# A change to a kernel

A Trainium2 kernel in Tile for eight cores. Each change is traced through the code before it is run; then its result is given, and at the end why.

## The inputs

From the reference program:

~~~python
kernel_name = 'mk_prb_d1_jaxref_r4_cb0548'
~~~

The reference program's inputs, by name, type and shape, before any split over the cores:

~~~text
L0_attn_hidden_states: bfloat16 [2, 4096, 256]
L0_attn_W_in: bfloat16 [256, 1288]
L0_attn_conv_w: bfloat16 [768, 4]
L0_attn_conv_b: bfloat16 [768]
L0_attn_dt_bias: bfloat16 [8]
L0_attn_A_log: bfloat16 [8]
L0_attn_D: bfloat16 [8]
L0_attn_rms_w: bfloat16 [512]
L0_attn_W_out: bfloat16 [512, 256]
L0_attn_ln_g: bfloat16 [256]
L0_attn_ln_b: bfloat16 [256]
L0_ffn_weight: bfloat16 [256, 256]
L0_ffn_aux_weight1: bfloat16 [256, 256]
L0_ffn_aux_weight2: bfloat16 [256, 256]
L0_ffn_bias: bfloat16 [256]
~~~

## The kernel

This version passes the check below. Parts that the changes do not touch are left out, as marked.

~~~python
import numpy as np
import concourse.bass as bass
from concourse import mybir
from concourse.replica_groups import get_cc_xor_peer_info
F32 = mybir.dt.float32
BF16 = mybir.dt.bfloat16
ACT = mybir.ActivationFunctionType
ALU = mybir.AluOpType
ET = mybir.EngineType
PSUM = bass.MemoryType.PSUM
P = 128
NC = 8
T = P * NC
DM = 256
NH = 8
# ... lines 16 to 18 left out
def bc(ap, axis, n):
    return ap.unsqueeze(axis).to_broadcast(
        list(ap.shape[:axis]) + [n] + list(ap.shape[axis:])
    )
# ... lines 23 to 26 left out
def kernel(tc, ins, outs):
# ... lines 28 to 36 left out
    import contextlib
    with contextlib.ExitStack() as st:
        cp = st.enter_context(tc.sbuf_pool(name="cp", bufs=1))
        wk = st.enter_context(tc.sbuf_pool(name="wk", bufs=2))
        ps_big = st.enter_context(tc.psum_pool(name="ps_big", bufs=3))
        ps_st = st.enter_context(tc.psum_pool(name="ps_st", bufs=2))
        ps_sm = st.enter_context(tc.psum_pool(name="ps_sm", bufs=2))
        ps_ms = st.enter_context(tc.psum_pool(name="ps_ms", bufs=1))
        srecv = cp.tile([P, 3, 528], BF16, name="srecv")
        recv = cp.tile([P, 7, NC, DM], BF16, name="recv")
        nc.vector.memset(srecv[:], 0.0)
        cc = st.enter_context(
            tc.collective(
                replica_groups=[list(range(8))],
                shared_outs=[srecv[:], recv[:]],
                sems=1 + NC,
            )
        )
        pid = nc.sync.partition_id()
        x_sb = cp.tile([P, NC + 1, DM], BF16, name="x_sb")
        nc.vector.memset(x_sb[:, NC, :], 0.0)
        xv = hs[bass.ds(pid * T, T), :].rearrange("(c p) d -> p c d", p=P)
        nc.sync.dma_start(out=x_sb[:, 0:4, :], in_=xv[:, 0:4, :])
        nc.sync.dma_start(out=x_sb[:, 4:8, :], in_=xv[:, 4:8, :])
        hp_ = nc.sync.snap((pid * T + (2 * 4096 - 3)) % (2 * 4096))
        nc.sync.dma_start(out=x_sb[0:3, NC, :], in_=hs[bass.ds(hp_, 3), :])
        hmask = cp.tile([P, 1], F32, name="hmask")
        nc.sync.dma_start(out=hmask[0:3, :], in_=mask_tab[bass.ds(pid, 1), :].to_broadcast([3, 1]))
        alog = cp.tile([P, NH], BF16, name="alog")
        nc.scalar.dma_start(out=alog[:], in_=ins[pfx + "A_log"][:].unsqueeze(0).to_broadcast([P, NH]))
        dtb = cp.tile([P, NH], BF16, name="dtb")
        nc.scalar.dma_start(out=dtb[:], in_=ins[pfx + "dt_bias"][:].unsqueeze(0).to_broadcast([P, NH]))
        convw = cp.tile([P, 6, 2, 4], BF16, name="convw")
        cwv = ins[pfx + "conv_w"][:, :].rearrange("(t b c) k -> c t b k", b=2, c=64)
        for sh in range(2):
            nc.scalar.dma_start(out=convw[64 * sh:64 * sh + 64], in_=cwv)
        convb = cp.tile([P, 2], BF16, name="convb")
        nc.scalar.dma_start(out=convb[:], in_=ins[pfx + "conv_b"][512:768].rearrange("(t p) -> p t", p=P))
        w_sb = cp.tile([P, 2, 1288], BF16, name="w_sb")
        wv = w_in[:, :].rearrange("(k p) n -> p k n", p=P)
        nc.scalar.dma_start(out=w_sb[:, :, 512:1288], in_=wv[:, :, 512:1288])
        cbx = cp.tile([P, 512], BF16, name="cbx")
        nc.vector.memset(cbx[:], 0.0)
        nc.sync.dma_start(out=cbx[0:1, :], in_=ins[pfx + "conv_b"][0:512].unsqueeze(0))
        dsb = cp.tile([P, NH], BF16, name="dsb")
        nc.sync.dma_start(out=dsb[:], in_=ins[pfx + "D"][:].unsqueeze(0).to_broadcast([P, NH]))
        nc.sync.dma_start(out=w_sb[:, :, 0:512], in_=wv[:, :, 0:512])
        ffw = cp.tile([P, 3, 2, DM], BF16, name="ffw")
        for i, nm in enumerate(["L0_ffn_weight", "L0_ffn_aux_weight1", "L0_ffn_aux_weight2"]):
            nc.sync.dma_start(out=ffw[:, i], in_=ins[nm][:, :].rearrange("(k p) n -> p k n", p=P))
        wo_sb = cp.tile([P, 4, DM], BF16, name="wo_sb")
        nc.sync.dma_start(out=wo_sb[:], in_=ins[pfx + "W_out"][:, :].rearrange("(k p) n -> p k n", p=P))
        rmsw = cp.tile([P, 4], BF16, name="rmsw")
        nc.sync.dma_start(out=rmsw[:], in_=ins[pfx + "rms_w"][:].rearrange("(t p) -> p t", p=P))
        g_bc = cp.tile([P, DM], BF16, name="g_bc")
        nc.sync.dma_start(out=g_bc[:], in_=ins[pfx + "ln_g"][:].unsqueeze(0).to_broadcast([P, DM]))
        b_bc = cp.tile([P, DM], BF16, name="b_bc")
        nc.sync.dma_start(out=b_bc[:], in_=ins[pfx + "ln_b"][:].unsqueeze(0).to_broadcast([P, DM]))
        fbias = cp.tile([P, DM], BF16, name="fbias")
        nc.vector.memset(fbias[:], 0.0)
        nc.sync.dma_start(out=fbias[0:1, :], in_=ins["L0_ffn_bias"][:].unsqueeze(0))
        ones = cp.tile([P, P], BF16, name="ones")
        nc.vector.memset(ones[:], 1.0)
        ident = cp.tile([P, P], BF16, name="ident")
        nc.gpsimd.affine_select(out=ident[:], in_=ones[:], pattern=[[-1, P]], compare_op=ALU.is_equal,
                                fill=0.0, base=0, channel_multiplier=1)
        triu = cp.tile([P, P], BF16, name="triu")
        nc.gpsimd.affine_select(out=triu[:], in_=ones[:], pattern=[[1, P]], compare_op=ALU.is_ge,
                                fill=0.0, base=0, channel_multiplier=-1)
        slow = cp.tile([P, P], BF16, name="slow")
        nc.gpsimd.affine_select(out=slow[:], in_=ones[:], pattern=[[-1, P]], compare_op=ALU.is_gt,
                                fill=0.0, base=0, channel_multiplier=1)
        e0 = cp.tile([P, P], BF16, name="e0")
        nc.gpsimd.affine_select(out=e0[:], in_=ones[:], pattern=[[0, P]], compare_op=ALU.is_equal,
                                fill=0.0, base=0, channel_multiplier=1)
        inv512 = cp.tile([P, 1], BF16, name="inv512")
        nc.vector.memset(inv512[:], 1.0 / 512.0)
        epsc = cp.tile([P, 1], F32, name="epsc")
        nc.vector.memset(epsc[:], EPS)
        cdiag = cp.tile([P, 6, 2, 2, 64], BF16, name="cdiag")
        order = [4, 0, 1, 2, 3]
        for ts in (slice(4, 6), slice(0, 2), slice(2, 4)):
            for sh in range(2):
                pr = slice(64 * sh, 64 * sh + 64)
                nc.gpsimd.affine_select(
                    out=cdiag[pr, ts].rearrange("p t b k c -> p (t b k) c"),
                    in_=convw[pr, ts].rearrange("p t b (k two) -> p (t b k) two", two=2)[:, :, sh:sh + 1].to_broadcast([64, 8, 64]),
                    pattern=[[0, 8], [-1, 64]], compare_op=ALU.is_equal, fill=0.0, base=0, channel_multiplier=1)
        dident = cp.tile([P, NH, P], BF16, name="dident")
        warm = ps_ms.tile([P, 512], F32, name="warm", tag="ms")
        wrhs = cp.tile([P, 512], BF16, name="wrhs")
        nc.vector.memset(wrhs[:], 0.0)
# ... lines 129 to 136 stand in the diff
        nbias = cp.tile([P, NC + 1], F32, name="nbias")
        xn = cp.tile([P, NC + 1, DM], BF16, name="xn")
        xnT = cp.tile([P, 2, T], BF16, name="xnT")
        xnTh = cp.tile([P, 2, 4], BF16, name="xnTh")
        def ln_norm(eng, c):
            eng.tensor_scalar(out=xn[:, c, :], in0=x_sb[:, c, :], scalar1=mv[:, c, 0:1],
                              scalar2=rstd[:, c:c + 1], op0=ALU.subtract, op1=ALU.mult)
        def ln_stats(cs):
            for c in cs:
                nc.vector.bn_stats(out=st6[:, c, :], in_=x_sb[:, c, :])
            for c in cs:
                nc.vector.bn_aggr(out=mv[:, c, :], in_=st6[:, c, :])
        def ln_rstd(lo, hi):
            nc.scalar.activation(rstd[:, lo:hi], mv[:, lo:hi, 1], ACT.Ln, bias=epsc[:])
            nc.scalar.activation(rstd[:, lo:hi], rstd[:, lo:hi], ACT.Exp, scale=-0.5)
        def ln_apply(lo):
            hi = lo + 4
            nc.vector.scalar_tensor_tensor(out=nbias[:, lo:hi], in0=mv[:, lo:hi, 0], scalar=-1.0, in1=rstd[:, lo:hi],
                                           op0=ALU.mult, op1=ALU.mult)
            ln_norm(nc.vector, lo)
            ln_norm(nc.vector, lo + 1)
            ln_norm(nc.vector, lo + 3)
            nc.scalar.activation(xn[:, lo + 2, :], x_sb[:, lo + 2, :], ACT.Identity, bias=nbias[:, lo + 2:lo + 3],
                                 scale=rstd[:, lo + 2:lo + 3])
        def xn_transpose(hf):
            for k in range(2):
                pt = ps_sm.tile([P, 512], BF16, name="pt", tag="sm")
                for j in range(4):
                    nc.tensor.transpose(pt[:, j * P:(j + 1) * P], xn[:, hf * 4 + j, k * P:(k + 1) * P], ident[:])
                nc.scalar.copy(xnT[:, k, hf * 512:(hf + 1) * 512], pt[:])
        ln_stats([0, 1, 2, 3])
        ln_rstd(0, 4)
        ln_stats([4, 5])
        ln_apply(0)
        xn_transpose(0)
        ln_stats([6, 7, NC])
        ln_rstd(4, 9)
        nc.vector.tensor_mul(rstd[0:3, NC:NC + 1], rstd[0:3, NC:NC + 1], hmask[0:3, :])
        ln_apply(4)
        ln_norm(nc.vector, NC)
        aexp = cp.tile([P, NH], F32, name="aexp")
        nc.scalar.activation(aexp[:], alog[:], ACT.Exp)
        xn_transpose(1)
        pth = ps_sm.tile([P, 2, 4], BF16, name="pth", tag="sm")
        for k in range(2):
            nc.tensor.transpose(pth[:, k, :], xn[:, NC, k * P:(k + 1) * P], ident[:, 0:4])
        nc.vector.tensor_copy(xnTh[:], pth[:])
        pre = cp.tile([P, 6, T + 4], BF16, name="pre")
        act = cp.tile([P, 2, T], BF16, name="act")
        convbf = cp.tile([P, 2], F32, name="convbf")
        nc.vector.tensor_copy(convbf[:], convb[:])
        def pre_proj(hf, t):
            pp = ps_big.tile([P, 512], F32, name="pp", tag="big")
            for k in range(2):
# ... lines 191 to 197 stand in the diff
                for sh in range(2):
                    nc.sync.dma_start(out=stk[64 * sh:64 * sh + 64, ts, b, j0:j1],
                                      in_=pre[64 * b:64 * b + 64, ts, j0 + sh:j1 + sh])
        def conv(hf, t):
            pc = ps_big.tile([P, 512], F32, name="pc", tag="big")
            for p in range(2):
                for b in range(2):
                    nc.tensor.matmul(pc[64 * b:64 * b + 64, :], lhsT=cdiag[:, t, b, p, :],
                                     rhs=stk[:, t, b, 1 + 2 * p + hf * 512:1 + 2 * p + hf * 512 + 512],
                                     start=(p == 0), stop=(p == 1), skip_group_check=True)
            nc.scalar.activation(act[:, t - 4, hf * 512:(hf + 1) * 512], pc[:], ACT.Silu, bias=convbf[:, t - 4:t - 3])
        php = ps_sm.tile([P, 6, 4], F32, name="php", tag="sm")
        for t in range(6):
            for k in range(2):
# ... lines 212 to 279 stand in the diff
        btok = cp.tile([P, NC, P], BF16, name="btok")
        sl = cp.tile([P, NC - 1, 512], BF16, name="sl")
        def b_tok(hf):
            pb = ps_sm.tile([P, 512], BF16, name="pb", tag="sm")
            for j in range(4):
# ... lines 285 to 291 stand in the diff
                    for p in range(2):
                        nc.tensor.matmul(px[:, t * P + 64 * b:t * P + 64 * b + 64],
                                         lhsT=stk[:, t, b, 1 + 2 * p + c * P:1 + 2 * p + (c + 1) * P],
# ... lines 295 to 305 stand in the diff
                nc.scalar.copy(sl[:, 0, :], pst[:])
                return
            sn = sl[:, c, :] if c < NC - 1 else ssend[:, 0:512]
            sd = wk.tile([P, 512], BF16, name="sd")
            nc.vector.tensor_tensor(out=heads(sd[:]), in0=heads(sl[:, c - 1, :]), in1=per_head(dec[:, c, :]), op=ALU.mult)
# ... lines 311 to 317 stand in the diff
            nc.scalar.activation(zs[:, t, hf * 512:(hf + 1) * 512], pz[:], ACT.Silu)
        fT = cp.tile([P, 2, DM], BF16, name="fT")
        uT = cp.tile([P, 2, DM], BF16, name="uT")
        fw = cp.tile([P, 2, DM], BF16, name="fw")
        def ffn_w(step):
            if step == 0:
                ptw = ps_sm.tile([P, 2, DM], BF16, name="ptw", tag="sm")
# ... lines 325 to 345 stand in the diff
            for j in range(2):
                nc.tensor.matmul(pf[:, j, :], lhsT=e0[:], rhs=fbias[:], start=True, stop=False)
                for k in range(2):
                    nc.tensor.matmul(pf[:, j, :], lhsT=xnT[:, k, (c + j) * P:(c + j + 1) * P], rhs=fw[:, k, :],
                                     start=False, stop=(k == 1))
            th = wk.tile([P, 2, DM], BF16, name="th")
            nc.scalar.activation(th[:], pf[:], ACT.Tanh)
            nc.gpsimd.tensor_tensor(out=tsum[:, c:c + 2], in0=tsum[:, c:c + 2], in1=th[:], op=ALU.add)
        gm = cp.tile([P, NC, P], BF16, name="gm")
        cdec = ecsb
        def g_half(hf):
            pg = ps_sm.tile([P, 4, P], F32, name="pg", tag="sm")
            for j in range(4):
                c = hf * 4 + j
                nc.tensor.matmul(pg[:, j, :], lhsT=act[:, 0, c * P:(c + 1) * P], rhs=act[:, 1, c * P:(c + 1) * P],
                                 start=True, stop=True)
            nc.vector.tensor_tensor(out=gm[:, hf * 4:hf * 4 + 4, :], in0=pg[:], in1=bc(triu[:], 1, 4), op=ALU.mult)
# ... lines 363 to 410 stand in the diff
            for q2 in range(q + 1, 4):
                peer = get_cc_xor_peer_info(arm.logical, q ^ q2, node_id_4=arm.node_id_4)
                cc.remote_dma(srecv[:, q, :], ssend[:], remote_sem=cc.sems[0], pid=peer.peer_pid,
                              routing_id=peer.peer_routing_id, dma_engine_mask=peer.peer_dma_mask)
            inc = 0
            for q2 in range(q):
                peer_l = arm.logical ^ q ^ q2
# ... lines 418 to 446 stand in the diff
        sI = pre[:].rearrange("p t j -> p (t j)")[:, 0:NC * 512].rearrange("p (c j) -> p c j", c=NC)
        msum = ps_ms.tile([P, 512], F32, name="msum", tag="ms")
# ... lines 449 to 468 stand in the diff
            nc.vector.tensor_tensor(out=s0, in0=ta[:], in1=srecv[:, 2, 0:512], op=ALU.add)
# ... lines 470 to 478 stand in the diff
                nc.tensor.matmul(o(h), lhsT=heads(xtok[:, c, :])[:, h // 2, :, h % 2], rhs=dident[:, h, :],
                                 start=(h < 2), stop=False, skip_group_check=True)
            for h in range(NH):
                nc.tensor.matmul(o(h), lhsT=heads(xdt[:, c, :])[:, h // 2, :, h % 2], rhs=mm[:, h, :], start=False,
                                 stop=False, skip_group_check=True)
            if c:
                for h in range(NH):
                    nc.tensor.matmul(o(h), lhsT=heads(sl[:, c - 1, :])[:, h // 2, :, h % 2], rhs=cdec[:, c, h, :],
                                     start=False, stop=False, skip_group_check=True)
# ... lines 488 to 497 stand in the diff
            for t in range(4):
# ... lines 499 to 542 stand in the diff
            base = arm.logical - rank
            if rank:
                peer = get_cc_xor_peer_info(arm.logical, rank, node_id_4=arm.node_id_4)
                for c in range(NC):
                    cc.remote_dma(recv[:, rank - 1, c, :], obuf[:, c, :], remote_sem=cc.sems[1 + c], pid=peer.peer_pid,
                                  routing_id=peer.peer_routing_id, dma_engine_mask=peer.peer_dma_mask)
            else:
                inc = sum(
                    bin(get_cc_xor_peer_info(base + r, r, node_id_4=arm.node_id_4).peer_dma_mask).count("1")
                    for r in range(1, 8)
                )
                for c in range(NC):
                    nc.sync.dma_start(out=ov[:, 0, c, :], in_=obuf[:, c, :])
                    cc.wait_inc(cc.sems[1 + c], inc, acquire=[recv[:, :, c, :]])
                    nc.sync.dma_start(out=ov[:, 1:8, c, :], in_=recv[:, :, c, :])
~~~

## The check

Each version is built for the chip and then run in the instruction-level simulator with its race detector on. The run must end, and the outputs must be finite and agree with the reference within bounds. A version can fail by a data race, a semaphore race, a deadlock, NaN or inf, wrong values, a read of memory that it has not written, or a refusal by the build. The simulator fills memory that was never written with NaN and refuses most reads of bytes that still belong to an earlier tile. Tile gives a tile its slot at its first write; tiles of one tag take their slots in the order in which the code first writes them, while other ready work may be reordered; a deadlock over slots is found when the kernel is built.

## Change 1, to the kernel above

~~~diff
--- before.py
+++ after.py
@@ -129,8 +129,7 @@
         for i in range(16):
             nc.tensor.matmul(warm[:], lhsT=ones[:], rhs=wrhs[:], start=True, stop=True)
         nc.scalar.preload_act_table_set("natural_log_exp_and_others")
-        ms1 = st.enter_context(contextlib.ExitStack())
-        ms1.enter_context(tc.manual_schedule(engines={ET.Activation, ET.DVE}))
+        st.enter_context(tc.manual_schedule(engines={ET.Activation, ET.DVE, ET.PE}))
         st6 = cp.tile([P, NC + 1, 6], F32, name="st6")
         mv = cp.tile([P, NC + 1, 2], F32, name="mv")
         rstd = cp.tile([P, NC + 1], F32, name="rstd")
@@ -191,7 +190,10 @@
                 nc.tensor.matmul(pp[:], lhsT=w_sb[:, k, 512 + t * P:512 + (t + 1) * P],
                                  rhs=xnT[:, k, hf * 512:(hf + 1) * 512], start=(k == 0), stop=(k == 1))
             dst = pre[:, t, 4 + hf * 512:4 + (hf + 1) * 512]
-            nc.scalar.copy(dst, pp[:])
+            if hf == 0 and t != 5:
+                nc.scalar.copy(dst, pp[:])
+            else:
+                nc.vector.tensor_copy(dst, pp[:])
         stk = cp.tile([P, 6, 2, T + 4], BF16, name="stk")
         def stack(ts, j0, j1):
             for b in range(2):
@@ -212,68 +214,6 @@
                 nc.tensor.matmul(php[:, t, :], lhsT=w_sb[:, k, 512 + t * P:512 + (t + 1) * P], rhs=xnTh[:, k, :],
                                  start=(k == 0), stop=(k == 1))
         nc.vector.tensor_copy(pre[:, :, 1:4], php[:, :, 0:3])
-        dtp = ps_sm.tile([P, NC, NH], F32, name="dtp", tag="sm")
-        for c in range(NC):
-            for k in range(2):
-                nc.tensor.matmul(dtp[:, c, :], lhsT=xnT[:, k, c * P:(c + 1) * P], rhs=w_sb[:, k, 1280:1288],
-                                 start=(k == 0), stop=(k == 1))
-        pre_proj(0, order[0])
-        pre_proj(0, order[1])
-        dtr = cp.tile([P, NC, NH], F32, name="dtr")
-        nc.vector.tensor_tensor(out=dtr[:], in0=dtp[:], in1=bc(dtb[:], 1, NC), op=ALU.add)
-        dta = cp.tile([P, NC * NH], F32, name="dta")
-        dtf = dtr[:].rearrange("p c h -> p (c h)")
-        nc.vector.scalar_tensor_tensor(out=dta[:], in0=dtf, scalar=-1.0, in1=dtf, op0=ALU.mult, op1=ALU.min)
-        nc.scalar.activation(dta[:], dta[:], ACT.Exp)
-        nc.scalar.activation(dta[:], dta[:], ACT.Ln, bias=1.0)
-        pre_proj(0, order[2])
-        pre_proj(0, order[3])
-        wst = cp.tile([P, 4, 6], F32, name="wst")
-        wmv = cp.tile([P, 4, 2], F32, name="wmv")
-        for t in range(2):
-            nc.vector.bn_stats(out=wst[:, t, :], in_=wo_sb[:, t, :])
-        dt = cp.tile([P, NC, NH], BF16, name="dt")
-        nc.vector.scalar_tensor_tensor(out=dta[:], in0=dtf, scalar=0.0, in1=dta[:], op0=ALU.max, op1=ALU.add)
-        dA = cp.tile([P, NC, NH], BF16, name="dA")
-        nc.vector.scalar_tensor_tensor(out=dA[:], in0=dta[:].rearrange("p (c h) -> p c h", h=NH), scalar=-1.0,
-                                       in1=bc(aexp[:], 1, NC), op0=ALU.mult, op1=ALU.mult)
-        nc.vector.tensor_copy(dt[:].rearrange("p c h -> p (c h)"), dta[:])
-        dAf = dA[:].rearrange("p c h -> p (c h)")
-        cums = ps_sm.tile([P, 5, 64], F32, name="cums", tag="sm")
-        nc.tensor.matmul(cums[:, 0, :], lhsT=slow[:], rhs=dAf, start=True, stop=True)
-        nc.tensor.matmul(cums[:, 1, :], lhsT=ones[:], rhs=dAf, start=True, stop=True)
-        for c in range(NC):
-            nc.tensor.matmul(cums[:, 2, c * NH:64], lhsT=ones[:], rhs=bc(dA[:, c, :], 1, NC - c), start=(c == 0),
-                             stop=(c == NC - 1), skip_group_check=True)
-        for t in range(2, 4):
-            nc.vector.bn_stats(out=wst[:, t, :], in_=wo_sb[:, t, :])
-        for t in range(4):
-            nc.vector.bn_aggr(out=wmv[:, t, :], in_=wst[:, t, :])
-        nc.tensor.matmul(cums[0:64, 3:5, :], lhsT=dAf, rhs=triu[:], start=True, stop=True)
-        decs = cp.tile([P, 3, NC, NH], BF16, name="decs")
-        nc.scalar.activation(decs[:].rearrange("p a c h -> p (a c h)"), cums[:, 0:3, :].rearrange("p a n -> p (a n)"),
-                             ACT.Exp)
-        dec, cumd = decs[:, 1], decs[:, 2]
-        ecs = cp.tile([64, P], BF16, name="ecs")
-        nc.scalar.activation(ecs[:], cums[0:64, 3:5, :].rearrange("p a n -> p (a n)"), ACT.Exp)
-        fdec = cp.tile([P, NC, NH], BF16, name="fdec")
-        nc.vector.tensor_tensor(out=fdec[:].rearrange("p c h -> p (c h)"), in0=decs[:, 0].rearrange("p c h -> p (c h)"),
-                                in1=dta[:], op=ALU.mult)
-        ssend = cp.tile([P, 528], BF16, name="ssend")
-        nc.vector.tensor_copy(ssend[:, 512:528].bitcast(F32), cums[:, 2, 56:64])
-        rmsf = cp.tile([P, 4], F32, name="rmsf")
-        nc.vector.tensor_copy(rmsf[:], rmsw[:])
-        woc = cp.tile([P, 4, DM], BF16, name="woc")
-        for t in range(4):
-            nc.vector.tensor_scalar(out=woc[:, t, :], in0=wo_sb[:, t, :], scalar1=wmv[:, t, 0:1],
-                                    scalar2=rmsf[:, t:t + 1], op0=ALU.subtract, op1=ALU.mult)
-        pre_proj(0, order[4])
-        stack(slice(4, 5), 1, 515)
-        stack(slice(0, 4), 1, 515)
-        ms1.close()
-        st.enter_context(tc.manual_schedule(engines={ET.Activation}))
-        nc.gpsimd.affine_select(out=dident[:], in_=bc(dsb[:], 2, P), pattern=[[0, NH], [-1, P]],
-                                compare_op=ALU.is_equal, fill=0.0, base=0, channel_multiplier=1)
         ecsb = cp.tile([P, NC, NH, P], BF16, name="ecsb")
         xtok = cp.tile([P, NC, 512], BF16, name="xtok")
         xdt = cp.tile([P, NC, 512], BF16, name="xdt")
@@ -285,7 +225,7 @@
                 nc.tensor.transpose(pb[:, j * P:(j + 1) * P], act[:, 0, (hf * 4 + j) * P:(hf * 4 + j + 1) * P], ident[:])
             nc.scalar.copy(btok[:, hf * 4:hf * 4 + 4, :].rearrange("p c n -> p (c n)"), pb[:])
         def conv_x(c):
-            px = ps_st.tile([P, 512], F32, name="px", tag="st")
+            px = ps_big.tile([P, 512], F32, name="px", tag="big")
             nc.tensor.matmul(px[:], lhsT=e0[:], rhs=cbx[:], start=True, stop=False, skip_group_check=True)
             for t in range(4):
                 for b in range(2):
@@ -295,11 +235,14 @@
                                          rhs=cdiag[:, t, b, p, :], start=False, stop=(p == 1), skip_group_check=True)
             nc.scalar.activation(xtok[:, c, :].rearrange("p (t q two) -> p t two q", t=4, two=2),
                                  px[:].rearrange("p (t two q) -> p t two q", t=4, two=2), ACT.Silu)
-        def state_chunk(c):
-            xf = wk.tile([P, 512], BF16, name="xf")
+        xfs = {}
+        def x_scale(c):
+            xf = xfs[c] = wk.tile([P, 512], BF16, name="xf", bufs=3)
             nc.vector.tensor_tensor(out=heads(xf[:]), in0=heads(xtok[:, c, :]), in1=per_head(fdec[:, c, :]), op=ALU.mult)
             nc.gpsimd.tensor_tensor(out=heads(xdt[:, c, :]), in0=heads(xtok[:, c, :]), in1=per_head(dt[:, c, :]),
                                     op=ALU.mult)
+        def state_chunk(c):
+            xf = xfs.pop(c)
             pst = ps_st.tile([P, 512], F32, name="pst", tag="st")
             nc.tensor.matmul(pst[:], lhsT=btok[:, c, :], rhs=xf[:], start=True, stop=True)
             if c == 0:
@@ -311,7 +254,7 @@
             nc.vector.tensor_tensor(out=sn, in0=sd[:], in1=pst[:], op=ALU.add)
         zs = cp.tile([P, 4, T], BF16, name="zs")
         def z_proj(hf, t):
-            pz = ps_big.tile([P, 512], F32, name="pz", tag="big")
+            pz = ps_sm.tile([P, 512], F32, name="pz", tag="sm")
             for k in range(2):
                 nc.tensor.matmul(pz[:], lhsT=w_sb[:, k, t * P:(t + 1) * P], rhs=xnT[:, k, hf * 512:(hf + 1) * 512],
                                  start=(k == 0), stop=(k == 1))
@@ -325,21 +268,21 @@
                 for i in range(2):
                     for j in range(2):
                         nc.tensor.transpose(ptw[:, j, i * P:(i + 1) * P], ffw[:, 0, i, j * P:(j + 1) * P], ident[:])
-                nc.scalar.copy(fT[:], ptw[:])
+                nc.vector.tensor_copy(fT[:], ptw[:])
             elif step == 1:
                 pu = ps_sm.tile([P, 2, DM], F32, name="pu", tag="sm")
                 for e in range(2):
                     for k in range(2):
                         nc.tensor.matmul(pu[:, e, :], lhsT=ffw[:, 1, k, e * P:(e + 1) * P], rhs=fT[:, k, :],
                                          start=(k == 0), stop=(k == 1))
-                nc.scalar.copy(uT[:], pu[:])
+                nc.vector.tensor_copy(uT[:], pu[:])
             else:
                 pu2 = ps_sm.tile([P, 2, DM], F32, name="pu2", tag="sm")
                 for i in range(2):
                     for k in range(2):
                         nc.tensor.matmul(pu2[:, i, :], lhsT=uT[:, k, i * P:(i + 1) * P], rhs=ffw[:, 2, k, :],
                                          start=(k == 0), stop=(k == 1))
-                nc.scalar.copy(fw[:], pu2[:])
+                nc.vector.tensor_copy(fw[:], pu2[:])
         tsum = cp.tile([P, NC, DM], BF16, name="tsum")
         def ffn(c):
             pf = ps_sm.tile([P, 2, DM], F32, name="pf", tag="sm")
@@ -363,48 +306,120 @@
         def c_decay(c):
             nc.vector.tensor_tensor(out=cdec[:, c], in0=ecsb[:, c], in1=bc(act[:, 1, c * P:(c + 1) * P], 1, NH),
                                     op=ALU.mult)
-        for t in order:
-            pre_proj(1, t)
+        dtp = ps_sm.tile([P, NC, NH], F32, name="dtp", tag="sm")
+        for c in range(NC):
+            for k in range(2):
+                nc.tensor.matmul(dtp[:, c, :], lhsT=xnT[:, k, c * P:(c + 1) * P], rhs=w_sb[:, k, 1280:1288],
+                                 start=(k == 0), stop=(k == 1))
+        pre_proj(0, order[0])
+        pre_proj(0, order[1])
+        dtr = cp.tile([P, NC, NH], F32, name="dtr")
+        nc.vector.tensor_tensor(out=dtr[:], in0=dtp[:], in1=bc(dtb[:], 1, NC), op=ALU.add)
+        dta = cp.tile([P, NC * NH], F32, name="dta")
+        dtf = dtr[:].rearrange("p c h -> p (c h)")
+        nc.vector.scalar_tensor_tensor(out=dta[:], in0=dtf, scalar=-1.0, in1=dtf, op0=ALU.mult, op1=ALU.min)
+        nc.scalar.activation(dta[:], dta[:], ACT.Exp)
+        nc.scalar.activation(dta[:], dta[:], ACT.Ln, bias=1.0)
+        pre_proj(0, order[2])
+        pre_proj(0, order[3])
+        wst = cp.tile([P, 4, 6], F32, name="wst")
+        wmv = cp.tile([P, 4, 2], F32, name="wmv")
+        ffn_w(0)
+        dt = cp.tile([P, NC, NH], BF16, name="dt")
+        nc.vector.scalar_tensor_tensor(out=dta[:], in0=dtf, scalar=0.0, in1=dta[:], op0=ALU.max, op1=ALU.add)
+        dA = cp.tile([P, NC, NH], BF16, name="dA")
+        nc.vector.scalar_tensor_tensor(out=dA[:], in0=dta[:].rearrange("p (c h) -> p c h", h=NH), scalar=-1.0,
+                                       in1=bc(aexp[:], 1, NC), op0=ALU.mult, op1=ALU.mult)
+        nc.vector.tensor_copy(dt[:].rearrange("p c h -> p (c h)"), dta[:])
+        dAf = dA[:].rearrange("p c h -> p (c h)")
+        cums = ps_sm.tile([P, 5, 64], F32, name="cums", tag="sm")
+        nc.tensor.matmul(cums[:, 0, :], lhsT=slow[:], rhs=dAf, start=True, stop=True)
+        nc.tensor.matmul(cums[:, 1, :], lhsT=ones[:], rhs=dAf, start=True, stop=True)
+        for c in range(NC):
+            nc.tensor.matmul(cums[:, 2, c * NH:64], lhsT=ones[:], rhs=bc(dA[:, c, :], 1, NC - c), start=(c == 0),
+                             stop=(c == NC - 1), skip_group_check=True)
+        nc.tensor.matmul(cums[0:64, 3:5, :], lhsT=dAf, rhs=triu[:], start=True, stop=True)
+        decs = cp.tile([P, 3, NC, NH], BF16, name="decs")
+        nc.scalar.activation(decs[:].rearrange("p a c h -> p (a c h)"), cums[:, 0:3, :].rearrange("p a n -> p (a n)"),
+                             ACT.Exp)
+        dec, cumd = decs[:, 1], decs[:, 2]
+        ecs = cp.tile([64, P], BF16, name="ecs")
+        nc.scalar.activation(ecs[:], cums[0:64, 3:5, :].rearrange("p a n -> p (a n)"), ACT.Exp)
+        fdec = cp.tile([P, NC, NH], BF16, name="fdec")
+        nc.vector.tensor_tensor(out=fdec[:].rearrange("p c h -> p (c h)"), in0=decs[:, 0].rearrange("p c h -> p (c h)"),
+                                in1=dta[:], op=ALU.mult)
+        ssend = cp.tile([P, 528], BF16, name="ssend")
+        nc.vector.tensor_copy(ssend[:, 512:528].bitcast(F32), cums[:, 2, 56:64])
+        ffn_w(1)
+        pre_proj(0, order[4])
+        stack(slice(4, 5), 1, 515)
+        stack(slice(0, 4), 1, 515)
+        nc.scalar.preload_act_table_set("silu_and_others")
+        nc.gpsimd.affine_select(out=dident[:], in_=bc(dsb[:], 2, P), pattern=[[0, NH], [-1, P]],
+                                compare_op=ALU.is_equal, fill=0.0, base=0, channel_multiplier=1)
+        dAtri = cp.tile([P, NC, NH, P], BF16, name="dAtri")
+        def tri(c):
+            nc.gpsimd.affine_select(out=dAtri[:, c], in_=bc(dA[:, c, :], 2, P), pattern=[[0, NH], [1, P]],
+                                    compare_op=ALU.is_ge, fill=0.0, base=0, channel_multiplier=-1)
+        for c in range(NC):
+            nc.gpsimd.tensor_tensor(out=tsum[:, c], in0=x_sb[:, c, :], in1=b_bc[:], op=ALU.add)
+        for c in range(NC):
+            tri(c)
+        pre_proj(1, 4)
         stack(slice(4, 5), 515, 1027)
+        pre_proj(1, 0)
+        z_proj(0, 0)
+        pre_proj(1, 1)
+        conv(0, 4)
+        pre_proj(1, 2)
+        ffn_w(2)
+        z_proj(0, 1)
+        pre_proj(1, 3)
         stack(slice(0, 4), 515, 1027)
+        b_tok(0)
+        pre_proj(0, 5)
+        z_proj(0, 2)
+        pre_proj(1, 5)
+        stack(slice(5, 6), 1, 1027)
         nc.sync.dma_start(out=ecs_dram[:, :], in_=ecs[:])
         nc.sync.dma_start(out=ecsb[:].rearrange("p c h l -> p (c h l)"),
                           in_=ecs_dram[:, :].rearrange("a b -> (a b)").unsqueeze(0).to_broadcast([P, 64 * P]))
-        ffn_w(0)
-        nc.scalar.preload_act_table_set("silu_and_others")
-        z_proj(0, 0)
-        z_proj(0, 1)
-        ffn_w(1)
-        conv(0, 4)
-        b_tok(0)
-        z_proj(0, 2)
+        z_proj(0, 3)
+        ffn(0)
         conv_x(0)
-        ffn_w(2)
         conv_x(1)
+        x_scale(0)
+        z_proj(1, 0)
+        conv_x(2)
+        x_scale(1)
         state_chunk(0)
-        z_proj(0, 3)
-        conv_x(2)
+        conv(1, 4)
+        conv_x(3)
+        x_scale(2)
         state_chunk(1)
-        pre_proj(0, 5)
-        conv_x(3)
-        state_chunk(2)
-        pre_proj(1, 5)
-        stack(slice(5, 6), 1, 1027)
-        conv(1, 4)
-        state_chunk(3)
         b_tok(1)
         conv_x(4)
-        z_proj(1, 0)
+        x_scale(3)
+        state_chunk(2)
+        z_proj(1, 1)
         conv_x(5)
+        x_scale(4)
+        state_chunk(3)
+        z_proj(1, 2)
+        conv_x(6)
+        x_scale(5)
         state_chunk(4)
-        z_proj(1, 1)
-        conv_x(6)
+        z_proj(1, 3)
+        conv_x(7)
+        x_scale(6)
         state_chunk(5)
-        z_proj(1, 2)
-        conv_x(7)
+        conv(0, 5)
+        x_scale(7)
         state_chunk(6)
-        z_proj(1, 3)
+        conv(1, 5)
+        g_half(0)
         state_chunk(7)
+        g_half(1)
         for arm in tc.SwitchCoreId([ET.Pool], n=128):
             rank = arm.logical % 8
             q = rank % 4
@@ -418,29 +433,24 @@
                 inc += bin(get_cc_xor_peer_info(peer_l, q ^ q2, node_id_4=arm.node_id_4).peer_dma_mask).count("1")
             if inc:
                 cc.wait_inc(cc.sems[0], inc, acquire=[srecv[:]])
-        dAtri = cp.tile([P, NC, NH, P], BF16, name="dAtri")
-        def tri(c):
-            nc.gpsimd.affine_select(out=dAtri[:, c], in_=bc(dA[:, c, :], 2, P), pattern=[[0, NH], [1, P]],
-                                    compare_op=ALU.is_ge, fill=0.0, base=0, channel_multiplier=-1)
-        tri(0)
-        tri(1)
-        for c in range(NC):
-            nc.gpsimd.tensor_tensor(out=tsum[:, c], in0=x_sb[:, c, :], in1=b_bc[:], op=ALU.add)
-        conv(0, 5)
-        conv(1, 5)
-        ffn(0)
-        g_half(0)
+        c_decay(0)
         ffn(2)
-        g_half(1)
+        c_decay(1)
         ffn(4)
+        c_decay(2)
         ffn(6)
-        for c in range(2, NC):
-            tri(c)
-        for c in range(NC):
-            c_decay(c)
+        c_decay(3)
+        rmsf = cp.tile([P, 4], F32, name="rmsf")
+        nc.vector.tensor_copy(rmsf[:], rmsw[:])
+        woc = cp.tile([P, 4, DM], BF16, name="woc")
+        for t in range(4):
+            nc.vector.bn_stats(out=wst[:, t, :], in_=wo_sb[:, t, :])
+        for t in range(4):
+            nc.vector.bn_aggr(out=wmv[:, t, :], in_=wst[:, t, :])
+        for t in range(4):
+            nc.vector.tensor_scalar(out=woc[:, t, :], in0=wo_sb[:, t, :], scalar1=wmv[:, t, 0:1],
+                                    scalar2=rmsf[:, t:t + 1], op0=ALU.subtract, op1=ALU.mult)
         nc.scalar.preload_act_table_set("natural_log_exp_and_others")
-        mms = {}
-        ys = {}
         pos = {}
         hcs = {}
         obuf = cp.tile([P, NC, DM], BF16, name="obuf")
@@ -449,20 +459,20 @@
         r1 = cp.tile([P, NC], F32, name="r1")
         r2 = cp.tile([P, NC], F32, name="r2")
         ss2 = cp.tile([P, NC], F32, name="ss2")
-        def decay_matrix(c):
-            mm = dAtri[:, c]
+        ees = {}
+        def seg_exp(c):
+            ees[c] = wk.tile([P, NH, P], BF16, name="ee")
             for i in range(2):
                 seg = ps_big.tile([P, 4, P], F32, name="seg", tag="big")
                 nc.tensor.matmul(seg[:], lhsT=slow[:], rhs=dAtri[:, c, 4 * i:4 * i + 4, :], start=True, stop=True)
-                ee = wk.tile([P, 4, P], BF16, name="ee")
-                nc.scalar.activation(ee[:], seg[:], ACT.Exp)
-                nc.vector.tensor_tensor(out=mm[:, 4 * i:4 * i + 4, :], in0=ee[:], in1=bc(gm[:, c, :], 1, 4), op=ALU.mult)
-            mms[c] = mm
+                nc.scalar.activation(ees[c][:, 4 * i:4 * i + 4, :], seg[:], ACT.Exp)
+        def decay_mul(c):
+            nc.vector.tensor_tensor(out=dAtri[:, c], in0=ees.pop(c)[:], in1=bc(gm[:, c, :], 1, NH), op=ALU.mult)
         def init_state():
             drx = cp.tile([P, 3, NH], BF16, name="drx")
             nc.scalar.activation(drx[:, 1:3], srecv[:, 1:3, 512:528].bitcast(F32), ACT.Exp)
             s0 = sI[:, 0, :]
-            ta = wk.tile([P, 512], BF16, name="ta")
+            ta = wk.tile([P, 512], BF16, name="ta", bufs=1)
             nc.vector.tensor_tensor(out=heads(ta[:]), in0=heads(srecv[:, 0, 0:512]), in1=per_head(drx[:, 1]), op=ALU.mult)
             nc.vector.tensor_tensor(out=ta[:], in0=ta[:], in1=srecv[:, 1, 0:512], op=ALU.add)
             nc.vector.tensor_tensor(out=heads(ta[:]), in0=heads(ta[:]), in1=per_head(drx[:, 2]), op=ALU.mult)
@@ -470,9 +480,10 @@
             for c in range(1, NC):
                 eng = nc.vector if c < 3 else nc.gpsimd
                 eng.tensor_tensor(out=heads(sI[:, c, :]), in0=heads(s0), in1=per_head(cumd[:, c - 1]), op=ALU.mult)
-        def y_chunk(c):
-            py = ps_st.tile([P, 4, P], F32, name="py", tag="st")
-            mm = mms.pop(c)
+        pys, yqs = {}, {}
+        def y_mm(c):
+            py = pys[c] = ps_st.tile([P, 4, P], F32, name="py", tag="st")
+            mm = dAtri[:, c]
             def o(h):
                 return py[64 * (h % 2):64 * (h % 2) + 64, h // 2, :]
             for h in range(NH):
@@ -488,10 +499,14 @@
             for h in range(NH):
                 nc.tensor.matmul(o(h), lhsT=heads(sI[:, c, :])[:, h // 2, :, h % 2], rhs=cdec[:, c, h, :],
                                  start=False, stop=True, skip_group_check=True)
+        def y_gate(c):
             y = wk.tile([P, 4, P], BF16, name="y")
-            nc.vector.tensor_tensor(out=y[:], in0=py[:], in1=zs[:, :, c * P:(c + 1) * P], op=ALU.mult)
+            nc.vector.tensor_tensor(out=y[:], in0=pys.pop(c)[:], in1=zs[:, :, c * P:(c + 1) * P], op=ALU.mult)
             ysq = wk.tile([P, 4, P], BF16, name="ysq")
             nc.scalar.activation(ysq[:], y[:], ACT.Square)
+            yqs[c] = y, ysq
+        def out_proj(c):
+            y, ysq = yqs.pop(c)
             if c % 2 == 0:
                 pos[c // 2] = ps_sm.tile([P, 2, DM], F32, name="po", tag="sm")
             po = pos[c // 2][:, c % 2, :]
@@ -499,44 +514,54 @@
                 nc.tensor.matmul(po, lhsT=y[:, t, :], rhs=woc[:, t, :], start=(t == 0), stop=(t == 3))
             for t in range(4):
                 nc.tensor.matmul(msum[:, c:c + 1], lhsT=ysq[:, t, :], rhs=inv512[:], start=(t == 0), stop=(t == 3))
-        def norm_a(p):
-            rr = r1[:, 2 * p:2 * p + 2]
-            nc.scalar.activation(rr, msum[:, 2 * p:2 * p + 2], ACT.Ln, bias=epsc[:])
-            nc.scalar.activation(rr, rr, ACT.Exp, scale=-0.5)
-            for j in range(2):
-                c = 2 * p + j
+        def norm_a(lo, hi):
+            nc.scalar.activation(r1[:, lo:hi], msum[:, lo:hi], ACT.Ln, bias=epsc[:])
+            nc.scalar.activation(r1[:, lo:hi], r1[:, lo:hi], ACT.Exp, scale=-0.5)
+            for c in range(lo, hi):
                 hcs[c] = wk.tile([P, DM], BF16, name="hc", bufs=4)
-                nc.vector.scalar_tensor_tensor(out=hcs[c][:], in0=pos[p][:, j, :], scalar=r1[:, c:c + 1],
+                nc.vector.scalar_tensor_tensor(out=hcs[c][:], in0=pos[c // 2][:, c % 2, :], scalar=r1[:, c:c + 1],
                                                in1=xn[:, c, :], op0=ALU.mult, op1=ALU.add)
-        def norm_b(p):
-            for j in range(2):
-                c = 2 * p + j
-                hsq = wk.tile([P, DM], BF16, name="hsq")
+        def norm_b(lo, hi):
+            for c in range(lo, hi):
+                hsq = wk.tile([P, DM], BF16, name="hsq", bufs=1)
                 nc.scalar.activation(hsq[:], hcs[c][:], ACT.Square, scale=1.0 / 16.0, accum_out=ss2[:, c:c + 1])
-        def norm_c(p):
-            rr = r2[:, 2 * p:2 * p + 2]
-            nc.scalar.activation(rr, ss2[:, 2 * p:2 * p + 2], ACT.Ln, bias=epsc[:])
-            nc.scalar.activation(rr, rr, ACT.Exp, scale=-0.5)
-            for j in range(2):
-                c = 2 * p + j
+            nc.scalar.activation(r2[:, lo:hi], ss2[:, lo:hi], ACT.Ln, bias=epsc[:])
+            nc.scalar.activation(r2[:, lo:hi], r2[:, lo:hi], ACT.Exp, scale=-0.5)
+        def norm_c(lo, hi):
+            for c in range(lo, hi):
                 uu = wk.tile([P, DM], BF16, name="uu")
                 nc.vector.scalar_tensor_tensor(out=uu[:], in0=hcs[c][:], scalar=r2[:, c:c + 1], in1=g_bc[:],
                                                op0=ALU.mult, op1=ALU.mult)
                 nc.vector.tensor_tensor(out=obuf[:, c, :], in0=uu[:], in1=tsum[:, c, :], op=ALU.add)
-        decay_matrix(0)
-        decay_matrix(1)
+        seg_exp(0)
         init_state()
-        for i in range(NC + 3):
-            if i + 2 < NC:
-                decay_matrix(i + 2)
-            if i % 2 == 0 and 2 <= i <= NC:
-                norm_a(i // 2 - 1)
-            if i < NC:
-                y_chunk(i)
-            if i % 2 == 0 and 2 <= i <= NC:
-                norm_b(i // 2 - 1)
-            if i % 2 == 1 and 3 <= i:
-                norm_c((i - 3) // 2)
+        decay_mul(0)
+        seg_exp(1)
+        c_decay(4)
+        decay_mul(1)
+        seg_exp(2)
+        c_decay(5)
+        y_mm(0)
+        decay_mul(2)
+        for i in range(NC):
+            if i + 1 < NC:
+                y_mm(i + 1)
+            y_gate(i)
+            if i + 3 < NC:
+                seg_exp(i + 3)
+            out_proj(i)
+            if i % 2 == 1 and i >= 3:
+                norm_c(i - 3, i - 1)
+            if i + 3 < NC:
+                decay_mul(i + 3)
+            if i < 2:
+                c_decay(6 + i)
+            if i % 2 == 1:
+                norm_a(i - 1, i + 1)
+            if i % 2 == 0 and i >= 2:
+                norm_b(i - 2, i)
+        norm_b(NC - 2, NC)
+        norm_c(NC - 2, NC)
         ov = out[:, :, :].rearrange("b t d -> (b t) d").rearrange("(r c p) d -> p r c d", r=8, p=P)
         for arm in tc.SwitchCoreId([ET.Pool, ET.SP], n=128):
             rank = arm.logical % 8
~~~

### Trace

1. The hunks in order.
 - Manual scheduling covers Activation, DVE and PE to the end. `ms1` and its close go.
 - `pre_proj` evacuates on DVE unless `hf == 0 and t != 5`.
 - The dt/decay block moves below the helper definitions. The `woc` statistics move further down.
 - `px` moves to tag `big` (3 banks) and `pz` to `sm` (2). `state_chunk` splits into `x_scale` and itself, with `xf` at 3 slots.
 - `ffn_w` copies move from ACT to DVE.
 - The projection/conv/state order is rewritten. `tri` and the `tsum` initialisation move before it.
 - `decay_matrix` becomes `seg_exp` and `decay_mul`, with `ee` at [P, 8, 128]. `ta` and `hsq` drop to one slot.
 - `y_chunk` becomes `y_mm`, `y_gate`, `out_proj`. The norms take ranges and the last loop is rewritten.

2. Do three engines held to written order deadlock over slots? With PE, ACT and DVE following the text, a slot cycle needs a tile's first write to stand above the last access of the tile whose slot it takes.
 - Tag `sm`: `pt` x4, `pth`, `php`, `dtp`, `ptw`, `cums`, `pu`, `pz`, and so on. `ptw` takes `php`'s slot, already copied into `pre[:, :, 1:4]`. `cums` takes `dtp`'s, read by `dtr`. `pu` takes `ptw`'s, copied to `fT`. The first `pz` takes `cums`'s, whose last read is the `ssend[:, 512:528]` copy, printed above `ffn_w(1)`. Later `pz`, `pu2`, `pb`, `pf` and `pg` are each drained inside their helper.
 - Tag `big`: `pp`, `pc`, `px`, `seg` are each drained in the helper that fills them.
 - Tag `ms`: `warm` is finished before `msum` is first written in `out_proj(0)`.

3. Tag `st`, two slots, in the last loop. `y_mm(0)` takes one and `y_mm(1)` at i=0 the other. `y_gate(0)` then reads `py(0)`, and `y_mm(2)` at i=1 comes after it. At i=6 `y_mm(7)` takes `py(5)`'s slot, and `y_gate(5)` ran at i=5. The preceding `pst` tiles end with `state_chunk(7)`. No cycle.

4. `po` in `sm`: pair p is filled by `out_proj(2p)` and `out_proj(2p+1)` and read by `norm_a(2p, 2p+2)` at i=2p+1. The next pair begins at i=2p+2. The second column group's start clears bits, not data, by the Trainium skill on PSUM, and the first group is already complete. The same holds for the `msum` columns.

5. SBUF slots in `wk`.
 - `xf`: `x_scale(0)`, `x_scale(1)`, `state_chunk(0)`, `x_scale(2)`, `state_chunk(1)`, ..., `x_scale(7)`, `state_chunk(6)`, `state_chunk(7)`. At most two are live against three slots.
 - `ee`: every `seg_exp(k)` is followed by `decay_mul(k)` before `seg_exp(k+1)`.
 - `hc`, four slots: `norm_a(4, 6)` at i=5 reuses tiles 0 and 1, last read by `norm_c(0, 2)` at i=3. `norm_a(6, 8)` at i=7 reuses 2 and 3, read at i=5.
 - `th`, two slots: `ffn(4)` needs the Pool add of `ffn(0)`. That add needs nothing from ACT later than its own `Tanh`, and the Pool switch sends `ssend`, which is complete by `state_chunk(7)`, printed above `ffn(2)`. No cycle, whichever way Pool orders add and switch.

6. Does the growth fit? `ee` 2048 to 4096 and `xf` 2048 to 3072 are up. `ta` 2048 to 1024 and `hsq` 1024 to 512 are down. Net +1536 bytes.
 - The printed `cp` tiles: `recv` 28672, `stk` 24672, `ecsb` 16384, `dAtri` 16384, `pre` 12336, `xtok`, `xdt` and `zs` 24576, `sl` 7168, `w_sb` 5152, `x_sb` and `xn` 9216. Then `xnT`, `act`, `tsum` and `obuf` 16384, `srecv` 3168, `cdiag` 3072, `ffw` 3072, `fT/uT/fw` 3072. Then `wo_sb`, `woc`, `dident`, `btok` and `gm` 10240, `cbx` and `wrhs` 2048, `ssend` 1056. The rest are small: 191894 in all.
 - `wk`: 3072 + 2048 + 2048 + 4096 + 1024 + 2048 + 2048 + 2048 + 512 + 1024 = 19968.
 - Together 211862. Rounding small tiles up to 32 bytes adds about 360, giving 212224.
 - The Trainium skill's SBUF page gives about 208 KiB usable. About 600 bytes remain. With `ta` and `hsq` at two slots the sum would be 213760, over the limit. It fits narrowly.

7. Are the conv inputs written first? `stack(..., 1, 515)` reads `pre` up to 515, inside half 0's 4..515. `conv(0, 4)` and `conv_x(3)` read `stk` to column 514. `stack(slice(4, 5), 515, 1027)` follows `pre_proj(1, 4)`. `stack(slice(0, 4), 515, 1027)` follows `pre_proj(1, 3)`, the last of 0 to 3. Tile 5 is stacked after both its projections, and `conv(0, 5)` and `conv(1, 5)` come later. `conv_x(7)` reaches column 1026, which is covered.

8. State chain: `b_tok(0)` follows `conv(0, 4)`, and `b_tok(1)` follows `conv(1, 4)` and precedes `state_chunk(4)`. Each `conv_x(c)` precedes `x_scale(c)`. `dec`, `dt` and `fdec` are assigned before any call that closes over them. `g_half` follows both convs of tile 5.

9. Could `decay_mul` overwrite `dAtri[:, c]` too early? Both `seg` matmuls of `seg_exp(c)` read it first, and `decay_mul(c)` needs their `ee`. `y_mm(c)` then reads the product: `y_mm(1)` at i=0 after `decay_mul(1)` in the prelude, `y_mm(3)` at i=2 after `decay_mul(3)` at i=0, `y_mm(7)` at i=6 after i=4. All `tri` calls now precede.

10. `cdec` is `ecsb` multiplied in place. Calls 0 to 3 follow the switch, 4 and 5 are in the prelude, 6 and 7 at i=0 and 1. `y_mm(4)` runs at i=3 and `y_mm(6)` at i=5. Each index is scaled exactly once and before its read. The `ecs_dram` round trip keeps its two DMAs in the same relative order; its declaration is left out.

11. `sI` aliases `pre`. All `stack` reads of `pre` are traced before `init_state`, so dependency tracking holds the overwrite back. `init_state` waits on `srecv`. Peers' sends read only their own `ssend`, computed above the wait, so no cross-core ring forms. Semaphore counts in the switch are untouched.

12. Norm ranges: `norm_a(0, 2)` at i=1, `norm_b(0, 2)` at i=2, `norm_c(0, 2)` at i=3; the last is `norm_a(6, 8)` at i=7, then `norm_b(6, 8)` and `norm_c(6, 8)` after the loop. All eight columns of `obuf` are filled. `woc` is complete before `out_proj(0)`.

13. Operand legality: the moved DVE copies read one PSUM tensor and write bf16 SBUF. `decay_mul` is all SBUF. Pool gets only SBUF operands (`x_sb`, `b_bc`, `dA`). Activation sets: the last early Exp (`ecs`) precedes the `silu_and_others` load. The final Exp/Ln/Square work follows the reload.

14. Weighing: no fault is found. The riskiest new access is `decay_mul` overwriting `dAtri[:, c]`, closed by `ees.pop(c)`, which makes it depend on the matmuls that read the old bytes. The remaining doubt is the SBUF margin of under 1 KiB. The forecast is a pass.

Verdict before the run: it passes the check (chance of passing: 86 in 100).

### Result

The version passed the check.

## Why change 1 passed

A near version read memory that it had not written, or went out of bounds:

~~~text
concourse.bass_interp.WorkerFailure: Worker process crashed during simulation: 1 (exit code 1), 2 (exit code 1), 3 (exit code 1), 4 (exit code 1), 5 (exit code 1), 6 (exit code 1), 7 (exit code 1), 8 (exit code 1)
Worker 1 raised RuntimeError: Attempt to read data for sbuf tensor tsum_302 (id: 54) accessed memory that's uninitialized
(The other workers' errors are in this exception's `raised`, and on stderr.)
~~~

From that version to this one:

~~~diff
--- before.py
+++ after.py
@@ -358,4 +358,12 @@
         nc.gpsimd.affine_select(out=dident[:], in_=bc(dsb[:], 2, P), pattern=[[0, NH], [-1, P]],
                                 compare_op=ALU.is_equal, fill=0.0, base=0, channel_multiplier=1)
+        dAtri = cp.tile([P, NC, NH, P], BF16, name="dAtri")
+        def tri(c):
+            nc.gpsimd.affine_select(out=dAtri[:, c], in_=bc(dA[:, c, :], 2, P), pattern=[[0, NH], [1, P]],
+                                    compare_op=ALU.is_ge, fill=0.0, base=0, channel_multiplier=-1)
+        for c in range(NC):
+            nc.gpsimd.tensor_tensor(out=tsum[:, c], in0=x_sb[:, c, :], in1=b_bc[:], op=ALU.add)
+        for c in range(NC):
+            tri(c)
         pre_proj(1, 4)
         stack(slice(4, 5), 515, 1027)
@@ -426,12 +434,4 @@
             if inc:
                 cc.wait_inc(cc.sems[0], inc, acquire=[srecv[:]])
-        dAtri = cp.tile([P, NC, NH, P], BF16, name="dAtri")
-        def tri(c):
-            nc.gpsimd.affine_select(out=dAtri[:, c], in_=bc(dA[:, c, :], 2, P), pattern=[[0, NH], [1, P]],
-                                    compare_op=ALU.is_ge, fill=0.0, base=0, channel_multiplier=-1)
-        tri(0)
-        tri(1)
-        for c in range(NC):
-            nc.gpsimd.tensor_tensor(out=tsum[:, c], in0=x_sb[:, c, :], in1=b_bc[:], op=ALU.add)
         c_decay(0)
         ffn(2)
@@ -441,6 +441,4 @@
         ffn(6)
         c_decay(3)
-        for c in range(2, NC):
-            tri(c)
         rmsf = cp.tile([P, 4], F32, name="rmsf")
         nc.vector.tensor_copy(rmsf[:], rmsw[:])
~~~

The place most easily broken is `tsum`. `ffn(0)` now stands above the core switch, just before `conv_x(0)`, and its last line, `nc.gpsimd.tensor_tensor(out=tsum[:, c:c + 2], in0=tsum[:, c:c + 2], in1=th[:], op=ALU.add)`, reads `tsum[:, 0:2]` as well as writing it. What keeps it right is the loop `nc.gpsimd.tensor_tensor(out=tsum[:, c], in0=x_sb[:, c, :], in1=b_bc[:], op=ALU.add)`, printed before `pre_proj(1, 4)` and so before `ffn(0)`.

In the near version that loop stood after the switch. Tile takes dependencies in the order in which the code is traced, so the add came first and the initialisation was held behind it. The message refuses a read of `tsum_302` as uninitialized. It names no instruction, but the add of `ffn(0)` is the only `tsum` access traced above the old loop; every other one follows the loop that writes all eight chunks. Had the read been let through, the later loop would also have overwritten the tanh term of chunks 0 and 1 (not run).

In the passing kernel before the change, the loop already stood before `ffn(0)`. The deciding rule, that a tile is written before it is read, comes from the message; the order comes from the code.

On a chip. No chip run of this version is shown, and a pass in the simulator leaves that open.

The trace in hindsight. One phrase is false: step 14 calls the overwrite of `dAtri[:, c]` a new access, but the old `decay_matrix` already wrote there, half by half, through `mm = dAtri[:, c]`. The order that step 14 relies on is right. Recounted, the 211862 bytes of step 6, the slot orders of steps 2 to 5 and the loop indices of steps 9 to 12 all hold.

The trace missed the access that the near version broke: step 1 lists the `tsum` initialisation as moved, and step 5 discusses the Pool add of `ffn(0)`, but no step asks who writes `tsum[:, 0:2]` before that add reads it.

Step 6 sums printed tiles only, and step 10 names the left-out `ecs_dram` declaration. The result settles the SBUF margin for the build.

To carry over. When a reordering moves a helper that accumulates in place, such as `ffn`, check that the line initialising its accumulator is still traced before the helper's first call.
